# Reordering of the GpSimd residual base, the ScalarE normalised-row copies and the last batch's routing work across four engines

A Trainium2 kernel in raw Bass, reviewed for correctness before it was run.

## The reference

~~~python
import numpy as np
import jax
import jax.numpy as jnp
def _softmax(x, axis=-1):
    return jax.nn.softmax(x, axis=axis)
def _gelu(x):
    return jax.nn.gelu(x, approximate=True)
def _silu(x):
    return jax.nn.silu(x)
def _sigmoid(x):
    return jax.nn.sigmoid(x)
def _layernorm(x, axis=-1, eps=1e-05):
    m = jnp.mean(x, axis=axis, keepdims=True)
    v = jnp.var(x, axis=axis, keepdims=True)
    return (x - m) / jnp.sqrt(v + eps)
def _scatter_add(tgt, idx, src, axis=0):
    return tgt.at[idx].add(src)
def _segment_sum(src, seg, n):
    return jax.ops.segment_sum(src, seg, n)
kernel_name = 'mk_seq_preln_d1_jaxref_r8_0cb931'
def setup_inputs(seed: int=0):
    np.random.seed(seed)
    _w = jnp.asarray
    def _L0_attn_setup():
        import jax, jax.numpy as jnp
        import numpy as np
        DIM = 128
        STATE = 128
        BATCH, SEQ = (4, 512)
        key = jax.random.key(seed)
        ks = jax.random.split(key, 12)
        s = 1.0 / np.sqrt(DIM)
        s4 = 1.0 / np.sqrt(DIM // 4)
        ss = 1.0 / np.sqrt(STATE)
        inp = {'x': jax.random.normal(ks[0], (BATCH, SEQ, DIM), dtype=jnp.float32), 'W_B': jax.random.uniform(ks[1], (DIM, STATE), minval=-s, maxval=s), 'b_B': jax.random.uniform(ks[2], (STATE,), minval=-s, maxval=s), 'W_C': jax.random.uniform(ks[3], (DIM, STATE), minval=-s, maxval=s), 'b_C': jax.random.uniform(ks[4], (STATE,), minval=-s, maxval=s), 'W_dt1': jax.random.uniform(ks[5], (DIM, DIM // 4), minval=-s, maxval=s), 'b_dt1': jax.random.uniform(ks[6], (DIM // 4,), minval=-s, maxval=s), 'W_dt2': jax.random.uniform(ks[7], (DIM // 4, STATE), minval=-s4, maxval=s4), 'b_dt2': jnp.full((STATE,), -4.0, dtype=jnp.float32), 'omega_base': jax.random.normal(ks[8], (STATE,)) * 0.1, 'D': jnp.ones((DIM,), dtype=jnp.float32), 'W_out': jax.random.uniform(ks[9], (STATE, DIM), minval=-ss, maxval=ss), 'b_out': jax.random.uniform(ks[10], (DIM,), minval=-ss, maxval=ss)}
        return inp
    _L0_attn_in = _L0_attn_setup()
    def _L0_ffn_setup():
        import jax, jax.numpy as jnp
        import numpy as np
        NUM_EXPERTS = 8
        TOP_K = 2
        FIXED_IDX = 0
        D_MODEL = 128
        D_FF = 512
        B, S = (4, 256)
        def _route(flat_x, Wr):
            logits = flat_x @ Wr.T
            probs = jax.nn.softmax(logits.astype(jnp.float32), axis=-1).astype(flat_x.dtype)
            fixed_probs = probs[:, FIXED_IDX:FIXED_IDX + 1]
            remaining = probs[:, 1:]
            other_probs, other_local = jax.lax.top_k(remaining, TOP_K - 1)
            other_idx = other_local + 1
            topk_idx = jnp.concatenate([jnp.full((flat_x.shape[0], 1), FIXED_IDX, dtype=jnp.int32), other_idx], axis=1)
            topk_probs = jnp.concatenate([fixed_probs, other_probs], axis=1)
            topk_probs = topk_probs / jnp.clip(topk_probs.sum(axis=-1, keepdims=True), 1e-09)
            gates = jnp.sum(jax.nn.one_hot(topk_idx, NUM_EXPERTS, dtype=topk_probs.dtype) * topk_probs[..., None], axis=1)
            return gates
        key = jax.random.key(seed)
        ks = jax.random.split(key, 5)
        scale_r = 1.0 / np.sqrt(D_MODEL)
        return {'x': jax.random.normal(ks[0], (B, S, D_MODEL), dtype=jnp.float32), 'Wr': jax.random.normal(ks[1], (NUM_EXPERTS, D_MODEL), dtype=jnp.float32) * scale_r, 'W1': jax.random.normal(ks[2], (NUM_EXPERTS, D_FF, D_MODEL), dtype=jnp.float32) * scale_r, 'W2': jax.random.normal(ks[3], (NUM_EXPERTS, D_MODEL, D_FF), dtype=jnp.float32) * (1.0 / np.sqrt(D_FF)), 'W3': jax.random.normal(ks[4], (NUM_EXPERTS, D_FF, D_MODEL), dtype=jnp.float32) * scale_r}
    _L0_ffn_in = _L0_ffn_setup()
    _d = {'L0_attn_x': _L0_attn_in['x'], 'L0_attn_W_B': _L0_attn_in['W_B'], 'L0_attn_b_B': _L0_attn_in['b_B'], 'L0_attn_W_C': _L0_attn_in['W_C'], 'L0_attn_b_C': _L0_attn_in['b_C'], 'L0_attn_W_dt1': _L0_attn_in['W_dt1'], 'L0_attn_b_dt1': _L0_attn_in['b_dt1'], 'L0_attn_W_dt2': _L0_attn_in['W_dt2'], 'L0_attn_b_dt2': _L0_attn_in['b_dt2'], 'L0_attn_omega_base': _L0_attn_in['omega_base'], 'L0_attn_D': _L0_attn_in['D'], 'L0_attn_W_out': _L0_attn_in['W_out'], 'L0_attn_b_out': _L0_attn_in['b_out'], 'L0_ffn_Wr': _L0_ffn_in['Wr'], 'L0_ffn_W1': _L0_ffn_in['W1'], 'L0_ffn_W2': _L0_ffn_in['W2'], 'L0_ffn_W3': _L0_ffn_in['W3']}
    _x0 = _d['L0_attn_x']
    _d['L0_attn_x'] = jax.random.normal(jax.random.fold_in(jax.random.key(seed), 1), (4, 512, 128), dtype=_x0.dtype)
    del _x0
    return _d
def reference(L0_attn_x, L0_attn_W_B, L0_attn_b_B, L0_attn_W_C, L0_attn_b_C, L0_attn_W_dt1, L0_attn_b_dt1, L0_attn_W_dt2, L0_attn_b_dt2, L0_attn_omega_base, L0_attn_D, L0_attn_W_out, L0_attn_b_out, L0_ffn_Wr, L0_ffn_W1, L0_ffn_W2, L0_ffn_W3):
    def _L0_attn_ref(x, W_B, b_B, W_C, b_C, W_dt1, b_dt1, W_dt2, b_dt2, omega_base, D, W_out, b_out):
        import jax, jax.numpy as jnp
        import numpy as np
        DIM = 128
        STATE = 128
        BATCH, SEQ = (4, 512)
        Bm = x @ W_B + b_B
        Cm = x @ W_C + b_C
        dt = jax.nn.softplus((x @ W_dt1 + b_dt1) @ W_dt2 + b_dt2)
        omega = omega_base * dt
        phi = jnp.cumsum(omega, axis=1)
        content = Bm * x[..., :STATE]
        cphi, sphi = (jnp.cos(phi), jnp.sin(phi))
        memory_real = jnp.cumsum(content * cphi, axis=1)
        memory_imag = jnp.cumsum(content * sphi, axis=1)
        retrieved = Cm * (memory_real * cphi + memory_imag * sphi)
        y = retrieved @ W_out + b_out + D * x
        return y
    def _L0_ffn_ref(x, Wr, W1, W2, W3):
        import jax, jax.numpy as jnp
        import numpy as np
        NUM_EXPERTS = 8
        TOP_K = 2
        FIXED_IDX = 0
        D_MODEL = 128
        D_FF = 512
        B, S = (4, 256)
        def _route(flat_x, Wr):
            logits = flat_x @ Wr.T
            probs = jax.nn.softmax(logits.astype(jnp.float32), axis=-1).astype(flat_x.dtype)
            fixed_probs = probs[:, FIXED_IDX:FIXED_IDX + 1]
            remaining = probs[:, 1:]
            other_probs, other_local = jax.lax.top_k(remaining, TOP_K - 1)
            other_idx = other_local + 1
            topk_idx = jnp.concatenate([jnp.full((flat_x.shape[0], 1), FIXED_IDX, dtype=jnp.int32), other_idx], axis=1)
            topk_probs = jnp.concatenate([fixed_probs, other_probs], axis=1)
            topk_probs = topk_probs / jnp.clip(topk_probs.sum(axis=-1, keepdims=True), 1e-09)
            gates = jnp.sum(jax.nn.one_hot(topk_idx, NUM_EXPERTS, dtype=topk_probs.dtype) * topk_probs[..., None], axis=1)
            return gates
        batch, seq, d_model = x.shape
        flat_x = x.reshape(batch * seq, d_model)
        gates = _route(flat_x, Wr)
        out = jnp.zeros_like(flat_x)
        for e in range(NUM_EXPERTS):
            h = jax.nn.silu(flat_x @ W1[e].T) * (flat_x @ W3[e].T)
            out = out + gates[:, e:e + 1] * (h @ W2[e].T)
        return out.reshape(batch, seq, d_model)
    x = L0_attn_x
    x = x + _L0_attn_ref(_layernorm(x, axis=-1), L0_attn_W_B, L0_attn_b_B, L0_attn_W_C, L0_attn_b_C, L0_attn_W_dt1, L0_attn_b_dt1, L0_attn_W_dt2, L0_attn_b_dt2, L0_attn_omega_base, L0_attn_D, L0_attn_W_out, L0_attn_b_out)
    x = x + _L0_ffn_ref(_layernorm(x, axis=-1), L0_ffn_Wr, L0_ffn_W1, L0_ffn_W2, L0_ffn_W3)
    return x
_drawn_inputs = setup_inputs
def setup_inputs(seed=0):
    import zlib
    import numpy as np
    out = dict(_drawn_inputs(seed))
    spreads = {'L0_attn_b_dt2': (-4.0, 0.2), 'L0_attn_D': (1.0, 0.2)}
    factors = {'L0_attn_W_dt1': 6.366,
     'L0_attn_b_dt1': 6.72,
     'L0_attn_W_dt2': 4.269,
     'L0_attn_b_out': 4.36}
    for name, (base, spread) in spreads.items():
        noise = np.random.default_rng([zlib.crc32(name.encode()), seed]).standard_normal(out[name].shape)
        drawn = base * np.exp(spread * noise) if base else spread * noise
        out[name] = jnp.asarray(drawn.astype(out[name].dtype))
    for name, factor in factors.items():
        out[name] = (out[name] * factor).astype(out[name].dtype)
    return out
~~~

## The kernel before

This version passed the check below.

Parts that the change does not touch are left out, as marked.

~~~python
from contextlib import ExitStack
import math
import numpy as np
import concourse.bass as bass
from concourse import mybir
P = 128
F32 = mybir.dt.float32
F32R = mybir.dt.float32r
BF16 = mybir.dt.bfloat16
I32 = mybir.dt.int32
U32 = mybir.dt.uint32
ALU = mybir.AluOpType
ACT = mybir.ActivationFunctionType
AX = mybir.AxisListType
BATCH, SEQ, DIM, DT_RANK = 4, 512, 128, 32
TOKENS = BATCH * SEQ
NT = TOKENS // P
TB = SEQ // P
EXPERTS, FF = 8, 512
NE = EXPERTS - 1
KF = FF // P
TILES = (TOKENS + NE * (P - 1)) // P
REGION = NT
TAIL = TILES - TOKENS // P
SORTED = NE * REGION + TAIL
ROW = DIM + 2
TOKENS_OFF = 2 * TOKENS
EPS = 1e-5
SET_LN_EXP, SET_SILU_SIN = 6, 18
MAGIC = 1.5 * 2.0 ** 23
ZROWS = 2
TWO_PI = 6.283185
def build(nc, x, rows, w_dt, w_att, w_ff, out, scratch):
    with ExitStack() as ctx:
        def sb(name, shape, dt=F32):
            return ctx.enter_context(nc.sbuf_tensor(name, shape, dt))
        def sem(name):
            return ctx.enter_context(nc.semaphore(name))
        bank = [ctx.enter_context(nc.psum_tensor(f"bank{i}", [P, 512], F32)) for i in range(8)]
# ... lines 40 to 48 left out
        turn = sb("turn", [P, 1])
        RANKS_AT = TB * EXPERTS
        half_pi = sb("half_pi", [P, 1])
        row = sb("row", [P, 2, DIM])
        ident = sb("ident", [P, P])
        tri = sb("tri", [P, P], BF16)
        ones_bf = sb("ones_bf", [P, P], BF16)
        zrow = sb("zrow", [P, ZROWS * ROW])
        minus_half = sb("minus_half", [P, NT])
        xt = sb("xt", [P, NT, DIM])
        st = sb("st", [P, NT, 6])
        mv = sb("mv", [P, NT, 2])
        rstd, vpe = sb("rstd", [P, NT]), sb("vpe", [P, NT])
        xn = sb("xn", [P, NT, DIM])
        xnD = sb("xnD", [P, 2, TB, DIM])
        spare = sb("spare", [P, 1])
        xnT = sb("xnT", [P, TOKENS])
        one = sb("one", [P, SEQ])
        x2 = xt
        xn2 = sb("xn2", [P, TB, DIM])
        xn2T = xn[:].rearrange("p j d -> p (j d)")
        xn2S = sb("xn2S", [P, SEQ])
        pay = sb("pay", [P, NT, ROW])
        sil = sb("sil", [P, 2, FF])
        hT0 = sb("hT0", [P, KF, SEQ])
        y0T = sb("y0T", [P, SEQ])
        y0 = xnT[:].rearrange("p (j d) -> p j d", d=DIM)
        ex = sb("ex", [P, NT, EXPERTS + 1])
        eq, pos3 = sb("eq", [P, TB, NE]), sb("pos3", [P, TB, NE])
        oh = sb("oh", [P, NT, NE], BF16)
        seen = sb("seen", [P, NE], BF16)
# ... lines 80 to 94 left out
        SPLIT = 2 * 3 * FF
        HELD = 5
        with ExitStack() as early:
            def eb(name, shape, dt=F32):
                return early.enter_context(nc.sbuf_tensor(name, shape, dt))
# ... lines 100 to 139 left out
        s_out = sem("s_out")
        def batch(t, b):
            return t[:, bass.ds(b * SEQ, SEQ)]
        def tiles(t, b):
            return t[:, bass.ds(b * TB, TB), :]
        def hold(eng):
            eng.wait_ge(c_id, 1)
        scr_tiles = scratch.rearrange("(t p) c -> t p c", p=P)
# ... lines 148 to 150 left out
        def _(sp):
            for b in range(BATCH):
                sp.dma_start(xt[:, b * TB:(b + 1) * TB, :],
                             x[b * SEQ:(b + 1) * SEQ, :].rearrange("(j p) d -> p j d", p=P)).then_inc(s_xb[b], 16)
            sp.dma_start(row[:], rows.partition_broadcast(P)).then_inc(s_v, 16)
            sp.wait_ge(s_w, 16)
            sp.dma_start(w_e0[:], w_ff[:, 0:3 * FF]).then_inc(s_e0, 16)
# ... lines 158 to 162 left out
            sp.dma_start(scratch.rearrange("(p t c) d -> p t (c d)", p=P, c=ZROWS),
                         zrow[:].rearrange("p (o c) -> p o c", o=1).to_broadcast([P, SORTED // ZROWS, ZROWS * ROW])).then_inc(s_zero, 16)
            for e in range(3, EXPERTS):
                sp.wait_ge(w_lo, e - 2)
# ... lines 167 to 172 left out
            for t in range(2):
                load_tile(t, t)
            sp.wait_ge(base_out, BATCH)
            sp.dma_start(out.rearrange("(j p) d -> p j d", p=P), y0).then_inc(s_base, 16)
            with sp.Fori(1, TILES // 2) as i:
                for q in range(2):
                    t = 2 * i + q
# ... lines 180 to 184 left out
        def _(pool):
            pool.memset(ident[:], 0.0).then_inc(c_ones, 1)
            pool.memset(ones_bf[:], 1.0).then_inc(c_ones, 1)
            pool.memset(minus_half[:], -0.5).then_inc(c_ones, 1)
            pool.memset(one[:], 1.0).then_inc(c_ones, 1)
            pool.wait_ge(c_ones, 4)
            pool.affine_select(out=ident[:], in_=ident[:], compare_op=ALU.not_equal, fill=1.0, base=0,
                               pattern=[[-1, P]], channel_multiplier=1).then_inc(c_id, 1)
            pool.affine_select(out=tri[:], in_=ones_bf[:], compare_op=ALU.is_ge, fill=0.0, base=-1,
                               pattern=[[1, P]], channel_multiplier=-1).then_inc(c_pool, 1)
            pool.memset(half_pi[:], math.pi / 2).then_inc(c_pool, 1)
            pool.memset(zrow[:], 0.0).then_inc(zeros_set, 1)
            for b in range(BATCH):
                of = slice(b * TB, (b + 1) * TB)
                pool.wait_ge(ln1_var, b + 1)
                pool.tensor_tensor(rstd[:, of], vpe[:, of], minus_half[:, of], ALU.pow).then_inc(ln1_rstd, 1)
            pool.iota(eidx[:], pattern=[[0, TB], [1, NE]], base=0, channel_multiplier=0,
                      allow_small_or_imprecise_dtypes=True).then_inc(c_pool, 1)
            pool.iota(starts[:], pattern=[[REGION, NE]], base=0, channel_multiplier=0,
                      allow_small_or_imprecise_dtypes=True).then_inc(c_pool, 1)
            pool.iota(tno[:], pattern=[[1, TILES], [0, NE]], base=0, channel_multiplier=0,
                      allow_small_or_imprecise_dtypes=True).then_inc(c_pool, 1)
            pool.iota(pay[:, :, DIM + 1:DIM + 2], pattern=[[P, NT], [0, 1]], base=-TOKENS_OFF, channel_multiplier=1,
                      allow_small_or_imprecise_dtypes=True).then_inc(tok_set, 1)
            pool.wait_ge(c_pool, 5)
            pool.tensor_copy(seen[:], starts[:]).then_inc(seen_set, 1)
            pool.tensor_scalar(magic_starts[:], starts[:], MAGIC, None, ALU.add).then_inc(seen_set, 1)
            pool.wait_ge(s_v, 16)
            pool.wait_ge(xn_ready, BATCH)
            with pool.Fori(0, BATCH // 2) as i:
                for q in range(2):
                    b = 2 * i + q
                    pool.tensor_tensor(xnD[:, q, :, :], tiles(xn, b), row[:, 0:1, :].to_broadcast([P, TB, DIM]), ALU.mult).then_inc(pstep, 1)
                    flat = tiles(xt, b)
                    pool.tensor_tensor(flat, flat, row[:, 1:2, :].to_broadcast([P, TB, DIM]), ALU.add).then_inc(pstep, 1)
                    pool.wait_ge(pstep, 2 * b + 2)
                    pool.tensor_tensor(spare[:], minus_half[:, 0:1], minus_half[:, 0:1], ALU.mult)
                    pool.tensor_tensor(flat, flat, xnD[:, q, :, :], ALU.add).then_inc(base_done, 1)
            def low_parts(e):
                pool.wait_ge(w_hi, e)
                pool.tensor_tensor(wx[:, e - 1, 1, :], stage[:, (e - 1) % 2, :],
                                   wx[:, e - 1, 0, :].bitcast(F32), ALU.subtract).then_inc(w_lo, 1)
            def sort_rows(b):
                pool.wait_ge(pay_gate, b + 1)
                pool.wait_ge(pay_done, b + 1)
                pool.wait_ge(pos_ready, b + 1)
                for j in range(b * TB, (b + 1) * TB):
                    pool.indirect_dma_start(scratch, bass.IndirectOffsetOnAxis(pos_i[:, j:j + 1], 0),
                                            pay[:, j, :], None).then_inc(s_sort, 16)
            def turned_contents(b):
                pool.wait_ge(cont_done, b + 1)
                pool.wait_ge(sin_done, b + 1)
                if b:
                    pool.wait_ge(mi_done, b)
                    pool.wait_ge(ret_done, b)
                pool.tensor_tensor(csn[:], batch(cont, b), sn[:], ALU.mult).then_inc(csn_done, 1)
                pool.wait_ge(cos_done, b + 1)
                pool.tensor_tensor(cc[:], batch(cont, b), cs[:], ALU.mult).then_inc(cc_done, 1)
            def retrieved_sin(b):
                pool.wait_ge(mi_done, b + 1)
                pool.tensor_tensor(mis[:], mi[:], sn[:], ALU.mult).then_inc(mis_done, 1)
            turned_contents(0)
            retrieved_sin(0)
            low_parts(1)
            turned_contents(1)
            for b, experts in enumerate(((2, 3), (4,), (5,), (6, 7))):
                pool.wait_ge(ln2_var, b + 1)
                pool.tensor_tensor(rstd[:, 0:TB], vpe[:, 0:TB], minus_half[:, 0:TB], ALU.pow).then_inc(ln2_rstd, 1)
                if b == 1:
                    pool.wait_ge(tok_set, 1)
                    pool.wait_ge(s_zero, 16)
                if b == 0:
                    retrieved_sin(1)
                elif b + 1 < BATCH:
                    turned_contents(b + 1)
                    retrieved_sin(b + 1)
                if b:
                    sort_rows(b - 1)
                for e in experts:
                    low_parts(e)
            sort_rows(BATCH - 1)
            pool.wait_ge(s_base, 16)
            for t in range(TILES):
                pool.wait_ge(dtok, t + 1)
                pool.wait_ge(dy, t + 1)
                pool.indirect_dma_start(out, bass.IndirectOffsetOnAxis(ytok[:, t:t + 1], 0),
                                        ys[:, t * DIM:(t + 1) * DIM], None, bounds_check=TOKENS - 1,
                                        oob_is_err=False, compute_op=ALU.add).then_inc(s_out, 16)
            pool.wait_ge(s_out, 16 * TILES)
        @block.scalar
        def _(act):
            act.dma_start(wd[:], w_dt).then_inc(s_wd, 16)
            act.dma_start(wa[:], w_att).then_inc(s_w, 16)
            def load_table(which):
                act.add_instruction(mybir.InstLoadActFuncSet(
                    name=nc.get_next_instruction_name(), act_func_set_id=which, ins=[], outs=[]))
            load_table(SET_LN_EXP)
            act.wait_ge(wdt_mm, 1)
            act.activation(wdt[:], bank[6][:, 0:DIM], ACT.Copy).then_inc(wdt_sb, 1)
            def keep_turned(b):
                act.wait_ge(xn_T, b + 1)
                act.activation(batch(xnT, b), bank[4 * (b % 2)][:], ACT.Copy).then_inc(xnT_ready, 1)
            def softplus(b):
                act.wait_ge(dt_mm, b + 1)
                act.wait_ge(bdt_sb, 1)
                act.activation(r_abs[:], bank[DT_BANK[b]][:], ACT.Abs, bias=bdt[:, 0:1]).then_inc(abs_done, 1)
                act.wait_ge(abs_done, b + 1)
                act.activation(batch(r_log, b), r_abs[:], ACT.Exp, scale=-1.0).then_inc(exp_done, 1)
                act.wait_ge(exp_done, b + 1)
                act.activation(batch(r_log, b), batch(r_log, b), ACT.Ln, bias=1.0).then_inc(log_done, 1)
            keep_turned(0)
            keep_turned(1)
# ... lines 297 to 300 left out
            softplus(2)
            softplus(3)
            load_table(SET_SILU_SIN)
            def phase(b, first=False):
                act.wait_ge(nf_done, b + 1)
                if not first:
                    act.wait_ge(ret_done, b)
                act.activation(naf[:], nf[:], ACT.Abs).then_inc(naf_done, 1)
                act.activation(sn[:], nf[:], ACT.Sin, scale=-TWO_PI).then_inc(sin_done, 1)
                act.wait_ge(naf_done, b + 1)
                act.activation(cs[:], naf[:], ACT.Sin, scale=-TWO_PI, bias=half_pi[:, 0:1]).then_inc(cos_done, 1)
            def high_parts(e):
                q = (e - 1) % 2
                act.wait_ge(s_st[q], 16 * ((e + 1) // 2))
                act.activation(wx[:, e - 1, 0, :], stage[:, q, :], ACT.Copy).then_inc(w_hi, 1)
            def keep_norm(b, first=False):
                hold(act)
                act.wait_ge(xn2_done, b + 1)
                act.activation(tiles(pay, b)[:, :, 0:DIM], xn2[:], ACT.Copy).then_inc(pay_done, 1)
                hold(act)
                act.wait_ge(xn2_T, b + 1)
                act.activation(batch(xn2T, b), bank[5][:], ACT.Copy).then_inc(xn2T_ready, 1)
                if not first:
                    act.wait_ge(lg_mm, b)
                act.activation(xn2S[:], bank[5][:], ACT.Copy).then_inc(xn2S_ready, 1)
            def silu0(b, k, first=False):
                act.wait_ge(h_mm, KF * b + k + 1)
                if not first or k >= 2:
                    act.wait_ge(h_done, KF * b + k - 1)
                act.activation(sil[:, k % 2, :], bank[2 * (k % 2)][:], ACT.Silu).then_inc(sil_done, 1)
            def keep_y0(b):
                act.wait_ge(down0_mm, KF * (b + 1))
                if b:
                    act.wait_ge(y0_T, b)
                act.activation(y0T[:], bank[DOWN0_BANK[b]][:], ACT.Copy).then_inc(y0T_ready, 1)
            def exponentials(b):
                load_table(SET_LN_EXP)
                act.wait_ge(z_ready, b + 1)
                act.activation(tiles(ex, b), tiles(ex, b), ACT.Exp).then_inc(rt_exp, 1)
                load_table(SET_SILU_SIN)
            act.wait_ge(c_pool, 2)
            phase(0, True)
            high_parts(1)
            high_parts(2)
            phase(1)
            high_parts(3)
            keep_norm(0, True)
            exponentials(0)
            high_parts(4)
            for b in range(1, BATCH):
                if b + 1 < BATCH:
                    phase(b + 1)
                silu0(b - 1, 0, b == 1)
                silu0(b - 1, 1, b == 1)
                keep_norm(b)
                silu0(b - 1, 2, b == 1)
                silu0(b - 1, 3, b == 1)
                exponentials(b)
                keep_y0(b - 1)
                if b + 4 < EXPERTS:
                    high_parts(b + 4)
            for k in range(KF):
                silu0(BATCH - 1, k)
            keep_y0(BATCH - 1)
            def turn_x(t, q, i, first=False):
                hold(act)
                act.wait_ge(xs_T, t + 1)
                act.wait_ge(s_xs[q], 16 * (i + 1))
                if not first:
                    act.wait_ge(dh_mm, t - 1)
                act.activation(xh[:, q, :], bank[5][:, 0:P], ACT.Copy).then_inc(xh_ready, 1)
                act.activation(gt[:, bass.ds(t, 1)], xs[:, q, DIM:DIM + 1], ACT.Copy).then_inc(dgate, 1)
            def high_h(t, q, first=False):
                act.wait_ge(dh_T, t + 1)
                if not first:
                    act.wait_ge(dy_mm, t - 1)
                act.activation(hh[:, q, :], bank[4 + 2 * q][:], ACT.Copy).then_inc(hh_ready, 1)
            def silu(t, q, first=False):
                act.wait_ge(dh1_mm, t + 1)
                if not first:
                    act.wait_ge(dh, t - 1)
                act.activation(sil[:, q, :], bank[2 * q][:], ACT.Silu).then_inc(dsil, 1)
            def keep_y(t, q):
                hold(act)
                act.wait_ge(dy_mm, t + 1)
                act.wait_ge(dgate, t + 1)
                act.activation(ys[:, bass.ds(t * DIM, DIM)], bank[7][:, 0:DIM], ACT.Copy,
                               scale=gt[:, bass.ds(t, 1)]).then_inc(dy, 1)
            turn_x(0, 0, 0, True)
# ... lines 390 to 413 left out
        def _(pe):
# ... lines 415 to 419 left out
            def turn(b):
                pe.wait_ge(xn_ready, b + 1)
                if b >= 2:
                    pe.wait_ge(xnT_ready, b - 1)
                for j in range(TB):
                    last = pe.transpose(bank[4 * (b % 2)][:, j * P:(j + 1) * P], xn[:, b * TB + j, :], ident[:])
                last.then_inc(xn_T, 1)
            def project_dt(b):
                pe.wait_ge(xnT_ready, b + 1)
                mm(bank[DT_BANK[b]][:], wdt[:], batch(xnT, b), start=True, stop=True).then_inc(dt_mm, 1)
            def project_b(b):
                pe.wait_ge(s_w, 16)
                if b >= 2:
                    pe.wait_ge(abs_done, b - 1)
                    pe.wait_ge(pos_done, b - 1)
                mm(bank[B_BANK[b]][:], wB, batch(xnT, b), start=True, stop=True).then_inc(b_mm, 1)
            def project_c(b):
                mm(bank[5][:], wC, batch(xnT, b), start=True, stop=True).then_inc(c_mm, 1)
            turn(0)
            turn(1)
            pe.wait_ge(wdt_sb, 1)
            pe.wait_ge(bdt_sb, 1)
            project_dt(0)
            turn(2)
            project_dt(1)
            project_b(0)
            turn(3)
            project_dt(2)
            project_b(1)
            project_dt(3)
            project_b(2)
            project_b(3)
            pe.wait_ge(abs_done, BATCH)
            pe.wait_ge(pos_done, BATCH)
            project_c(0)
            def out_proj(b, first=False):
                pe.wait_ge(ret_done, b + 1)
                if not first:
                    pe.wait_ge(x2_done, b)
                for j in range(TB):
                    last = mm(bank[4][:, j * DIM:(j + 1) * DIM], ret[:, j * P:(j + 1) * P], wO, start=True, stop=True)
                last.then_inc(y_mm, 1)
            def turn2(b, first=False):
                pe.wait_ge(xn2_done, b + 1)
                pe.wait_ge(ret_done, b + 1)
                for j in range(TB):
                    last = pe.transpose(bank[5][:, j * P:(j + 1) * P], xn2[:, j, :], ident[:])
                last.then_inc(xn2_T, 1)
            def logits(b, first=False):
                pe.wait_ge(xn2S_ready, b + 1)
                if not first:
                    pe.wait_ge(z_ready, b)
                    pe.wait_ge(rank_read, b)
                for j in range(TB):
                    last = mm(bank[6][:, j * EXPERTS:(j + 1) * EXPERTS], xn2S[:, j * P:(j + 1) * P], wR, start=True, stop=True)
                last.then_inc(lg_mm, 1)
            def hidden0(b, k):
                if b or k >= 2:
                    pe.wait_ge(h_done, KF * b + k - 1)
                pair = 2 * (k % 2)
                mm(bank[pair][:], w_e0[:, k * P:(k + 1) * P], batch(xn2T, b), start=True, stop=True)
                mm(bank[pair + 1][:], w_e0[:, FF + k * P:FF + (k + 1) * P], batch(xn2T, b), start=True, stop=True).then_inc(h_mm, 1)
            def down0(b, k):
                pe.wait_ge(h_done, KF * b + k + 1)
                if k == 0:
                    if b == BATCH - 1:
                        pe.wait_ge(x2_done, BATCH)
                    elif b:
                        pe.wait_ge(base_out, b)
                mm(bank[DOWN0_BANK[b]][:], w_e0[:, 2 * FF + k * DIM:2 * FF + (k + 1) * DIM], hT0[:, k, :],
                   start=(k == 0), stop=(k == KF - 1)).then_inc(down0_mm, 1)
            def turn_y0(b):
                pe.wait_ge(y0T_ready, b + 1)
                for j in range(TB):
                    last = pe.transpose(bank[DOWN0_BANK[b]][:, j * P:(j + 1) * P], y0T[:, j * P:(j + 1) * P], ident[:])
                last.then_inc(y0_T, 1)
            def ranks(b):
                pe.wait_ge(oh_done, b + 1)
                pe.wait_ge(z_ready, b + 1)
# ... lines 499 to 502 left out
                at = RANKS_AT
                past = seen[:].rearrange("p (o e) -> p o e", o=1).to_broadcast([P, TB, NE])
                mm(bank[6][:, at:at + TB * NE], tri[:], tiles(oh, b), start=True, stop=False)
                mm(bank[6][:, at:at + TB * NE], ones_bf[:], past, start=False, stop=False)
                for j in range(TB - 1):
                    after = oh[:, b * TB + j:b * TB + j + 1, :].to_broadcast([P, TB - 1 - j, NE])
                    last = mm(bank[6][:, at + (j + 1) * NE:at + TB * NE], ones_bf[:], after, start=False, stop=(j == TB - 2))
                if b == BATCH - 1:
                    at += TB * NE
                    mm(bank[6][:, at:at + NE], ones_bf[:], seen[:], start=True, stop=False)
                    for j in range(TB):
                        last = mm(bank[6][:, at:at + NE], ones_bf[:], oh[:, b * TB + j, :], start=False, stop=(j == TB - 1))
                last.then_inc(rank_mm, 1)
            out_proj(0, True)
# ... lines 517 to 519 left out
            pe.wait_ge(s_e0, 16)
            pe.wait_ge(cont_done, BATCH)
            for b in range(1, BATCH):
                out_proj(b)
                if b >= 2:
                    turn_y0(b - 2)
                hidden0(b - 1, 0)
                ranks(b - 1)
                hidden0(b - 1, 1)
                turn2(b)
                down0(b - 1, 0)
                hidden0(b - 1, 2)
                logits(b)
                if b + 1 < BATCH:
                    project_c(b + 1)
                down0(b - 1, 1)
                hidden0(b - 1, 3)
                down0(b - 1, 2)
                down0(b - 1, 3)
            b = BATCH - 1
            hidden0(b, 0)
            ranks(b)
            turn_y0(b - 1)
            hidden0(b, 1)
            for k in range(KF):
                down0(b, k)
                if k + 2 < KF:
                    hidden0(b, k + 2)
            def turn_x(t, q, i, first=False):
                pe.wait_ge(s_xs[q], 16 * (i + 1))
                if not first:
                    pe.wait_ge(xl_ready, t)
                pe.transpose(bank[5][:, 0:P], xs[:, q, 0:DIM], ident[:]).then_inc(xs_T, 1)
            PARTS = ((0, 0), (1, 0), (0, 1))
            def weights(e, part, at, n):
                return wx[:, bass.ds(e, 1), part, at:at + n].rearrange("p o n -> p (o n)")
            def up(bk, m, e, t, q):
                for n, (low, part) in enumerate(PARTS):
                    last = mm(bank[bk][:], (xh, xl)[low][:, q, :], weights(e, part, m * FF, FF), start=(n == 0), stop=(n == 2))
                return last
            def expert(t):
                return pe.value_load(expert_of[0:1, bass.ds(t, 1)], min_val=0, max_val=NE - 1)
            def turn_h(t, q, first=False):
                pe.wait_ge(dh, t + 1)
                if not first:
                    pe.wait_ge(hl_ready, t - 1)
                for k in range(KF):
                    last = pe.transpose(bank[4 + 2 * q][:, k * P:(k + 1) * P], hN[:, q, k * P:(k + 1) * P], ident[:])
                last.then_inc(dh_T, 1)
            def down(t, q, first=False):
                e = expert(t)
                pe.wait_ge(hl_ready, t + 1)
                if first:
                    pe.wait_ge(base_out, BATCH)
                else:
                    pe.wait_ge(dy, t)
                n = 0
# ... lines 577 to 613 left out
        def _(dve):
# ... lines 615 to 631 left out
            def normalise(b):
                dve.wait_ge(ln1_rstd, b + 1)
                for j in range(b * TB, (b + 1) * TB):
                    last = dve.tensor_scalar(xn[:, j, :], xt[:, j, :], mv[:, j, 0:1], rstd[:, j:j + 1],
                                             ALU.subtract, ALU.mult)
                last.then_inc(xn_ready, 1)
            def positive(b):
                dve.wait_ge(abs_done, b + 1)
                dve.tensor_scalar(batch(r_pos, b), bank[DT_BANK[b]][:], bdt[:, 0:1], 0.0, ALU.add, ALU.max).then_inc(pos_done, 1)
            def contents(b):
                dve.wait_ge(b_mm, b + 1)
                dve.scalar_tensor_tensor(out=batch(cont, b), in0=bank[B_BANK[b]][:], scalar=vec[:, 0:1], in1=batch(xnT, b),
                                         op0=ALU.add, op1=ALU.mult).then_inc(cont_done, 1)
            statistics1(0)
            statistics1(1)
# ... lines 647 to 650 left out
            dve.wait_ge(s_w, 16)
            dve.tensor_tensor(bdt[:], bank[6][:, DIM:DIM + 1], vec[:, 2:3], ALU.add).then_inc(bdt_sb, 1)
            dve.tensor_scalar(turn[:], vec[:, 3:4], 1.0 / (2.0 * math.pi), None, ALU.mult).then_inc(c_dve, 1)
            statistics1(3)
            normalise(2)
# ... lines 656 to 667 left out
            def memory_sin(b):
                dve.wait_ge(csn_done, b + 1)
                if b:
                    dve.wait_ge(mis_done, b)
                dve.tensor_tensor_scan(mi[:], one[:], csn[:], 0.0, ALU.mult, ALU.add).then_inc(mi_done, 1)
            def memory_cos(b):
                dve.wait_ge(cc_done, b + 1)
                link(dve.tensor_tensor_scan(mr[:], one[:], cc[:], 0.0, ALU.mult, ALU.add))
            def retrieve(b):
# ... lines 677 to 682 left out
                dve.scalar_tensor_tensor(out=ret[:], in0=bank[5][:], scalar=vec[:, 1:2], in1=mr[:],
                                         op0=ALU.add, op1=ALU.mult).then_inc(ret_done, 1)
            def residual(b):
                dve.wait_ge(y_mm, b + 1)
                dve.wait_ge(base_done, b + 1)
                dve.tensor_tensor(tiles(x2, b), bank[4][:].rearrange("p (j d) -> p j d", j=TB), tiles(xt, b),
                                  ALU.add).then_inc(x2_done, 1)
                dve.wait_ge(x2_done, b + 1)
                for j in range(TB):
# ... lines 692 to 694 left out
            def normalise2(b):
                dve.wait_ge(ln2_rstd, b + 1)
                if b:
                    dve.wait_ge(xn2_T, b)
                    dve.wait_ge(pay_done, b)
                for j in range(TB):
# ... lines 701 to 705 left out
            def choose(b):
                dve.wait_ge(lg_mm, b + 1)
                lg = bank[6][:, 0:TB * EXPERTS].rearrange("p (j e) -> p j e", j=TB)
                chosen = lg[:, :, 1:EXPERTS]
# ... lines 710 to 713 left out
                link(dve.scalar_tensor_tensor(out=eq[:], in0=eq[:], scalar=-16.0, in1=eidx[:], op0=ALU.mult, op1=ALU.add))
                dve.tensor_tensor(tiles(ex, b)[:, :, 0:EXPERTS], lg, over(mx8, EXPERTS), ALU.subtract).then_inc(z_ready, 1)
                link(dve.tensor_reduce(mn[:], eq[:], AX.X, ALU.min))
                dve.tensor_tensor(tiles(oh, b), eq[:], over(mn, NE), ALU.is_equal).then_inc(oh_done, 1)
            def positions(b):
                dve.wait_ge(rank_mm, b + 1)
                rank = bank[6][:, RANKS_AT:RANKS_AT + TB * NE].rearrange("p (j e) -> p j e", j=TB)
                dve.tensor_tensor(pos3[:], rank, tiles(oh, b), ALU.mult).then_inc(rank_read, 1)
                dve.wait_ge(rank_read, b + 1)
                link(dve.tensor_reduce(pos[:], pos3[:], AX.X, ALU.add))
                dve.tensor_copy(pos_i[:, b * TB:(b + 1) * TB], pos[:]).then_inc(pos_ready, 1)
            def count_seen(b):
                link(dve.tensor_reduce(seen_b[:], tiles(oh, b).rearrange("p j e -> p e j"), AX.X, ALU.add))
                dve.tensor_tensor(seen[:], seen[:], seen_b[:], ALU.add).then_inc(seen_done, 1)
            def gates(b):
                dve.wait_ge(rt_exp, b + 1)
                exb = tiles(ex, b)
# ... lines 731 to 739 left out
                dve.tensor_tensor(tiles(pay, b)[:, :, DIM:DIM + 1].rearrange("p j o -> p (j o)"), two[1], gs[:],
                                  ALU.mult).then_inc(pay_gate, 1)
                link(dve.tensor_tensor(g0[:, b * TB:(b + 1) * TB], two[0], gs[:], ALU.mult))
            def hidden0(b, k):
                dve.wait_ge(sil_done, KF * b + k + 1)
                if b:
                    dve.wait_ge(down0_mm, KF * (b - 1) + k + 1)
                dve.tensor_tensor(hT0[:, k, :], sil[:, k % 2, :], bank[2 * (k % 2) + 1][:], ALU.mult).then_inc(h_done, 1)
            def add_expert0(b):
                dve.wait_ge(y0_T, b + 1)
                for j in range(TB):
# ... lines 751 to 777 left out
            for b in range(1, BATCH):
                more = b + 1 < BATCH
                if more:
                    phases(b + 1)
                residual(b)
                gates(b - 1)
                if b >= 2:
                    add_expert0(b - 2)
                hidden0(b - 1, 0)
                normalise2(b)
                positions(b - 1)
                count_seen(b - 1)
                if more:
                    memory_sin(b + 1)
                hidden0(b - 1, 1)
                if more:
                    memory_cos(b + 1)
                hidden0(b - 1, 2)
                if more:
                    retrieve(b + 1)
                choose(b)
                hidden0(b - 1, 3)
            b = BATCH - 1
            hidden0(b, 0)
            positions(b)
            at = RANKS_AT + TB * NE
            link(dve.tensor_scalar(ntile[:], bank[6][:, at:at + NE], 1.0 / P, (P - 1.0) / P - 0.5 + 0.5 / P, ALU.mult, ALU.add))
            link(dve.tensor_scalar(ntile[:], ntile[:], MAGIC, None, ALU.add))
            link(dve.tensor_tensor(ntile[:], ntile[:], magic_starts[:], ALU.subtract))
            gates(b)
            link(dve.tensor_tensor_scan(tends[:], one[:, 0:NE], ntile[:], 0.0, ALU.mult, ALU.add))
            ends, skips = (t[:].rearrange("p (o e) -> p o e", o=1).to_broadcast([P, TILES, NE]) for t in (tends, spare_tiles))
            dve.tensor_scalar(spare_tiles[:], ntile[:], -1.0, float(REGION), ALU.mult, ALU.add)
            link(dve.tensor_tensor(tcmp[:], tno[:], ends, ALU.is_ge))
            link(dve.tensor_reduce(texp[:], tcmp[:], AX.X, ALU.add))
            dve.tensor_scalar(expert_of[:], texp[:], NE - 1.0, None, ALU.min).then_inc(experts_ready, 1)
            link(dve.tensor_tensor(tcmp[:], tcmp[:], skips, ALU.mult))
            link(dve.tensor_reduce(tskip[:], tcmp[:], AX.X, ALU.add))
            dve.tensor_tensor(place_of[:], tskip[:], tno[:, :, 0:1].rearrange("p t o -> p (t o)"), ALU.add).then_inc(places_ready, 1)
            add_expert0(b - 1)
            for k in range(1, KF):
                hidden0(b, k)
            add_expert0(b)
            def token(t, q, i):
                dve.wait_ge(s_xs[q], 16 * (i + 1))
                dve.tensor_scalar(ytok[:, bass.ds(t, 1)], xs[:, q, DIM + 1:DIM + 2], float(TOKENS_OFF), None,
                                  ALU.add).then_inc(dtok, 1)
            def low_x(t, q, first=False):
                dve.wait_ge(xh_ready, t + 1)
                if not first:
                    dve.wait_ge(dh_mm, t - 1)
                dve.tensor_tensor(xl[:, q, :], bank[5][:, 0:P], xh[:, q, :].bitcast(F32), ALU.subtract).then_inc(xl_ready, 1)
            def low_h(t, q, first=False):
                dve.wait_ge(hh_ready, t + 1)
                if not first:
                    dve.wait_ge(dy_mm, t - 1)
                dve.tensor_tensor(hl[:, q, :], bank[4 + 2 * q][:], hh[:, q, :].bitcast(F32), ALU.subtract).then_inc(hl_ready, 1)
            def hidden(t, q, first=False):
                dve.wait_ge(dsil, t + 1)
                dve.wait_ge(dh_mm, t + 1)
                if not first:
                    dve.wait_ge(dh_T, t - 1)
                dve.tensor_tensor(hN[:, q, :], sil[:, q, :], bank[2 * q + 1][:], ALU.mult).then_inc(dh, 1)
            for t in range(2):
                token(t, t, 0)
# ... lines 843 to 851 left out
            hidden(2, 0)
            with dve.Fori(1, TILES // 2 - 1) as i:
                for q in (1, 0):
                    t = 2 * i + 2 - q
# ... lines 856 to 863 left out
_OUT = (BATCH, SEQ, DIM)
def kernel(**a):
# ... lines 866 to 884 left out
    for name, v in put.items():
        v = np.ascontiguousarray(v)
        arrays[name + "_in"] = v
        args.append(nc.dram_tensor(name + "_in", v.shape, mybir.dt.from_np(v.dtype), kind="ExternalInput").ap())
    out = nc.dram_tensor("out_0", [TOKENS, DIM], F32, kind="ExternalOutput").ap()
    scratch = nc.dram_tensor("sorted_rows", [SORTED * P, ROW], F32, kind="Internal").ap()
# ... lines 891 to 894 left out
~~~

## The change

The change shortens the path from the last batch's routing to the expert tiles. GpSimd computes the residual base batch by batch as each normalised batch arrives, instead of in one loop that waits for all four, and splits expert 7's weights after the last sort has been issued. ScalarE hands the transposed rows to the router first. For the last batch the ranks, positions and gates run before the shared expert's remaining blocks, so the final row sort starts earlier.

~~~diff
--- before.py
+++ after.py
@@ -60,9 +60,8 @@
         mv = sb("mv", [P, NT, 2])
         rstd, vpe = sb("rstd", [P, NT]), sb("vpe", [P, NT])
         xn = sb("xn", [P, NT, DIM])
         xnD = sb("xnD", [P, 2, TB, DIM])
-        spare = sb("spare", [P, 1])
         xnT = sb("xnT", [P, TOKENS])
         one = sb("one", [P, SEQ])
         x2 = xt
         xn2 = sb("xn2", [P, TB, DIM])
@@ -209,18 +208,15 @@
             pool.wait_ge(c_pool, 5)
             pool.tensor_copy(seen[:], starts[:]).then_inc(seen_set, 1)
             pool.tensor_scalar(magic_starts[:], starts[:], MAGIC, None, ALU.add).then_inc(seen_set, 1)
             pool.wait_ge(s_v, 16)
-            pool.wait_ge(xn_ready, BATCH)
-            with pool.Fori(0, BATCH // 2) as i:
-                for q in range(2):
-                    b = 2 * i + q
-                    pool.tensor_tensor(xnD[:, q, :, :], tiles(xn, b), row[:, 0:1, :].to_broadcast([P, TB, DIM]), ALU.mult).then_inc(pstep, 1)
-                    flat = tiles(xt, b)
-                    pool.tensor_tensor(flat, flat, row[:, 1:2, :].to_broadcast([P, TB, DIM]), ALU.add).then_inc(pstep, 1)
-                    pool.wait_ge(pstep, 2 * b + 2)
-                    pool.tensor_tensor(spare[:], minus_half[:, 0:1], minus_half[:, 0:1], ALU.mult)
-                    pool.tensor_tensor(flat, flat, xnD[:, q, :, :], ALU.add).then_inc(base_done, 1)
+            def base(b):
+                pool.wait_ge(xn_ready, b + 1)
+                xb, wide = tiles(xt, b), [P, TB, DIM]
+                pool.tensor_tensor(xnD[:, b % 2, :, :], tiles(xn, b), row[:, 0:1, :].to_broadcast(wide), ALU.mult).then_inc(pstep, 1)
+                pool.tensor_tensor(xb, xb, row[:, 1:2, :].to_broadcast(wide), ALU.add).then_inc(pstep, 1)
+                pool.wait_ge(pstep, 2 * b + 2)
+                pool.tensor_tensor(xb, xb, xnD[:, b % 2, :, :], ALU.add).then_inc(base_done, 1)
             def low_parts(e):
                 pool.wait_ge(w_hi, e)
                 pool.tensor_tensor(wx[:, e - 1, 1, :], stage[:, (e - 1) % 2, :],
                                    wx[:, e - 1, 0, :].bitcast(F32), ALU.subtract).then_inc(w_lo, 1)
@@ -242,13 +238,16 @@
                 pool.tensor_tensor(cc[:], batch(cont, b), cs[:], ALU.mult).then_inc(cc_done, 1)
             def retrieved_sin(b):
                 pool.wait_ge(mi_done, b + 1)
                 pool.tensor_tensor(mis[:], mi[:], sn[:], ALU.mult).then_inc(mis_done, 1)
+            base(0)
+            base(1)
             turned_contents(0)
             retrieved_sin(0)
+            base(2)
             low_parts(1)
             turned_contents(1)
-            for b, experts in enumerate(((2, 3), (4,), (5,), (6, 7))):
+            for b, experts in enumerate(((2, 3), (4,), (5,), (6,))):
                 pool.wait_ge(ln2_var, b + 1)
                 pool.tensor_tensor(rstd[:, 0:TB], vpe[:, 0:TB], minus_half[:, 0:TB], ALU.pow).then_inc(ln2_rstd, 1)
                 if b == 1:
                     pool.wait_ge(tok_set, 1)
@@ -259,11 +258,14 @@
                     turned_contents(b + 1)
                     retrieved_sin(b + 1)
                 if b:
                     sort_rows(b - 1)
+                if b == 0:
+                    base(3)
                 for e in experts:
                     low_parts(e)
             sort_rows(BATCH - 1)
+            low_parts(7)
             pool.wait_ge(s_base, 16)
             for t in range(TILES):
                 pool.wait_ge(dtok, t + 1)
                 pool.wait_ge(dy, t + 1)
@@ -312,21 +314,19 @@
             def high_parts(e):
                 q = (e - 1) % 2
                 act.wait_ge(s_st[q], 16 * ((e + 1) // 2))
                 act.activation(wx[:, e - 1, 0, :], stage[:, q, :], ACT.Copy).then_inc(w_hi, 1)
-            def keep_norm(b, first=False):
-                hold(act)
+            def keep_norm(b):
+                act.wait_ge(xn2_T, b + 1)
+                if b:
+                    act.wait_ge(lg_mm, b)
+                act.activation(xn2S[:], bank[5][:], ACT.Copy).then_inc(xn2S_ready, 1)
+                act.activation(batch(xn2T, b), bank[5][:], ACT.Copy).then_inc(xn2T_ready, 1)
                 act.wait_ge(xn2_done, b + 1)
                 act.activation(tiles(pay, b)[:, :, 0:DIM], xn2[:], ACT.Copy).then_inc(pay_done, 1)
-                hold(act)
-                act.wait_ge(xn2_T, b + 1)
-                act.activation(batch(xn2T, b), bank[5][:], ACT.Copy).then_inc(xn2T_ready, 1)
-                if not first:
-                    act.wait_ge(lg_mm, b)
-                act.activation(xn2S[:], bank[5][:], ACT.Copy).then_inc(xn2S_ready, 1)
-            def silu0(b, k, first=False):
+            def silu0(b, k):
                 act.wait_ge(h_mm, KF * b + k + 1)
-                if not first or k >= 2:
+                if b or k >= 2:
                     act.wait_ge(h_done, KF * b + k - 1)
                 act.activation(sil[:, k % 2, :], bank[2 * (k % 2)][:], ACT.Silu).then_inc(sil_done, 1)
             def keep_y0(b):
                 act.wait_ge(down0_mm, KF * (b + 1))
@@ -343,20 +343,24 @@
             high_parts(1)
             high_parts(2)
             phase(1)
             high_parts(3)
-            keep_norm(0, True)
+            keep_norm(0)
             exponentials(0)
             high_parts(4)
             for b in range(1, BATCH):
                 if b + 1 < BATCH:
                     phase(b + 1)
-                silu0(b - 1, 0, b == 1)
-                silu0(b - 1, 1, b == 1)
+                silu0(b - 1, 0)
+                silu0(b - 1, 1)
                 keep_norm(b)
-                silu0(b - 1, 2, b == 1)
-                silu0(b - 1, 3, b == 1)
-                exponentials(b)
+                silu0(b - 1, 2)
+                if b + 1 < BATCH:
+                    silu0(b - 1, 3)
+                    exponentials(b)
+                else:
+                    exponentials(b)
+                    silu0(b - 1, 3)
                 keep_y0(b - 1)
                 if b + 4 < EXPERTS:
                     high_parts(b + 4)
             for k in range(KF):
@@ -433,8 +437,10 @@
                     pe.wait_ge(abs_done, b - 1)
                     pe.wait_ge(pos_done, b - 1)
                 mm(bank[B_BANK[b]][:], wB, batch(xnT, b), start=True, stop=True).then_inc(b_mm, 1)
             def project_c(b):
+                if b:
+                    pe.wait_ge(xn2T_ready, b)
                 mm(bank[5][:], wC, batch(xnT, b), start=True, stop=True).then_inc(c_mm, 1)
             turn(0)
             turn(1)
             pe.wait_ge(wdt_sb, 1)
@@ -533,13 +539,14 @@
                 if b + 1 < BATCH:
                     project_c(b + 1)
                 down0(b - 1, 1)
                 hidden0(b - 1, 3)
+                if b == BATCH - 1:
+                    ranks(b)
                 down0(b - 1, 2)
                 down0(b - 1, 3)
             b = BATCH - 1
             hidden0(b, 0)
-            ranks(b)
             turn_y0(b - 1)
             hidden0(b, 1)
             for k in range(KF):
                 down0(b, k)
@@ -795,17 +802,20 @@
                 hidden0(b - 1, 2)
                 if more:
                     retrieve(b + 1)
                 choose(b)
+                if b == BATCH - 1:
+                    positions(b)
+                    gates(b)
                 hidden0(b - 1, 3)
             b = BATCH - 1
             hidden0(b, 0)
-            positions(b)
             at = RANKS_AT + TB * NE
             link(dve.tensor_scalar(ntile[:], bank[6][:, at:at + NE], 1.0 / P, (P - 1.0) / P - 0.5 + 0.5 / P, ALU.mult, ALU.add))
             link(dve.tensor_scalar(ntile[:], ntile[:], MAGIC, None, ALU.add))
             link(dve.tensor_tensor(ntile[:], ntile[:], magic_starts[:], ALU.subtract))
-            gates(b)
+            add_expert0(b - 1)
+            hidden0(b, 1)
             link(dve.tensor_tensor_scan(tends[:], one[:, 0:NE], ntile[:], 0.0, ALU.mult, ALU.add))
             ends, skips = (t[:].rearrange("p (o e) -> p o e", o=1).to_broadcast([P, TILES, NE]) for t in (tends, spare_tiles))
             dve.tensor_scalar(spare_tiles[:], ntile[:], -1.0, float(REGION), ALU.mult, ALU.add)
             link(dve.tensor_tensor(tcmp[:], tno[:], ends, ALU.is_ge))
@@ -813,10 +823,9 @@
             dve.tensor_scalar(expert_of[:], texp[:], NE - 1.0, None, ALU.min).then_inc(experts_ready, 1)
             link(dve.tensor_tensor(tcmp[:], tcmp[:], skips, ALU.mult))
             link(dve.tensor_reduce(tskip[:], tcmp[:], AX.X, ALU.add))
             dve.tensor_tensor(place_of[:], tskip[:], tno[:, :, 0:1].rearrange("p t o -> p (t o)"), ALU.add).then_inc(places_ready, 1)
-            add_expert0(b - 1)
-            for k in range(1, KF):
+            for k in range(2, KF):
                 hidden0(b, k)
             add_expert0(b)
             def token(t, q, i):
                 dve.wait_ge(s_xs[q], 16 * (i + 1))
~~~

## The check

The check is the build for the chip, then a run in the instruction-level simulator with its race detector on. The run must end, and the outputs must be finite and agree with the reference within bounds. The ways it can end:

A. it passes
B. a data race: two accesses to the same memory (SBUF, PSUM or DRAM) that nothing orders, a PSUM bank conflict among them
C. a semaphore race: a wait that different increments can meet, or an increment or clear that is not ordered with a wait and can change what the wait sees
D. deadlock or hang: instructions wait on each other for ever, whether the build finds the cycle, the simulator stops, or the run times out
E. NaN or inf turns up in an output or on the way
F. wrong values: finite, but they differ from the reference by more than the check allows
G. a read of memory that was never written or still holds another tile's data, or an access out of bounds
H. the build refuses the kernel: no space, an operand or instruction that the hardware rules do not allow, or a check of the builder such as low-precision accumulation
I. the chip stops the program with an error

## The review, before the run

**Bank 5 and `xn2T`.** ScalarE now fills `xn2S` before `xn2T`. Of the two copies `logits(b)` waits only on `xn2S_ready`, so that wait no longer shows that the second read of bank 5 has ended or that `xn2T` is written.

The next writer of bank 5 is `project_c(b+1)`, which now has `pe.wait_ge(xn2T_ready, b)`, meaning batch b is kept. `turn2(b+1)` follows it and waits for `ret_done`.

`hidden0` has no wait of its own on `xn2T`. For batches 0 to 2 the preceding `project_c(1..3)` supplies it. The call for batch 1 must lie in the omitted lines after `out_proj(0, True)`.

Batch 3 has no `project_c(4)`, so another chain is needed. `hidden0(3,0)` waits `h_done >= 11`, which is DVE `hidden0(2,2)`. That waits `sil_done >= 11`, which is `silu0(2,2)`, issued on ScalarE after `keep_norm(3)`. The Trainium skill (PSUM page) calls the ScalarE queue strict FIFO, and the old code relied on the same completion order. The chain also covers the first expert transpose into bank 5.

**`xn2T` over `xn`.** Batch b overwrites `xn` batch b, which `base(b)` reads. `base_done` b+1 precedes `residual(b)`, `xn2_done`, `turn2(b)` and then the copy. The late `base(3)` reads another slice than `keep_norm(0)` writes.

**GpSimd base.** `pstep` gains 2 per batch and the third operation waits for 2b+2. That is 2, 4, 6 and 8, in call order. The same-engine semaphore wait orders the third operation behind the first two, so the dropped `spare` operation carried no ordering.

`base(2)` reuses `xnD[:, 0]` after `base(1)` waited `pstep >= 4`, which lies behind `base(0)`'s last read. `xn_ready` b+1 covers every DVE read of `xt` batch b before the in-place add.

`residual(3)` needs `base_done` 4. `base(3)` sits behind `retrieved_sin(1)`, which needs only `mi_done` 2. There is no cycle.

**Last batch, deadlock.**
- PE reaches `ranks(3)` after `hidden0(2,3)`, which needs `h_done` 10; DVE gives that before `choose(3)`.
- `ranks(3)` needs `oh_done` 4 and `z_ready` 4, both from `choose(3)`, which needs only `lg_mm` 4 from the earlier `logits(3)`.
- DVE `positions(3)` needs `rank_mm` 4. `gates(3)` needs `rt_exp` 4, and ScalarE runs `exponentials(3)` before `silu0(2,3)`, so neither waits on the postponed DVE `hidden0(2,3)`.
- DVE `hidden0(2,3)` then needs `sil_done` 12. `down0(2,3)`, `keep_y0(2)`, `turn_y0(2)` and `add_expert0(2)` follow in that order.
- DVE `hidden0(3,1)` needs `sil_done` 14 and `down0_mm` 10; both arrive. The remaining loop is `range(2, KF)`, so all four blocks run once.

**Bank 6.** `ranks(3)` writes columns 32 to 66 after `choose(3)` has finished with the logits. `logits(3)` already waited `rank_read` 3. The tile-count read still follows `positions(3)`'s wait on `rank_mm`. Expert `turn_h` for q=1 needs `dh` from later DVE work.

**Other buffers.** `seen` holds batches 0 to 2, since `count_seen(2)` precedes `choose(3)`. `xn2` is protected by `xn2_T` and `pay_done` in `normalise2`. `sort_rows(3)` keeps its three waits. `hold` waited on `c_id`, set once early, so its removal loses no needed order. The helper signatures match every visible call.

**Least trusted place.** `low_parts(7)` now follows `sort_rows(BATCH - 1)`. SP needs `w_lo` only up to 5, so nothing stalls there. The expert matmuls must wait for `w_lo` 7 directly, because the path through the sort does not cover it. That wait would be in omitted PE lines. An explicit wait is the natural form, since PE also needs `wx`'s high parts, but it cannot be quoted.

Numerics: the operations and their operand order are the same. SBUF use shrinks by one small tensor.

A 0.85, B 0.07, C 0.01, D 0.03, E 0.005, F 0.015, G 0.01, H 0.01, I 0.00
Forecast: A

## The result

The version passed the check.

## An earlier try

An earlier version of this change failed with a data race:

~~~text
PsumBankConflict: PSUM bank conflict (core 0): PE WRITE(bank5) and the earlier Activation READ(bank5) both use PSUM bank 5, partitions 0-31, and nothing orders them: the earlier instruction is Activation instruction #30 and engine PE is only synchronized with Activation instructions through #29. Two engines may not access one 2048-byte PSUM bank within the same 32-partition quadrant at the same time, reads included and whether or not their bytes overlap (here partitions 0-127 on Activation and 0-127 on PE): the bank is one single-ported RAM per partition and the hardware does not arbitrate. On trn2 the NEFF runs to completion and NRT reports TRAINIUM_NC_ERROR_TYPE_PSUM_COLLISION (NRT_EXEC_COMPLETED_WITH_ERR, code 1004), a colliding read can return corrupted data and a colliding Activation or DVE write is mostly dropped; measured for every pairing of a PE write, an Activation read or write and a DVE read or write in one block, clean across quadrants and across banks. Order the two with a semaphore wait, or put them on different banks. (neuron-cc's scheduler fences such pairs, in a pass concourse does not run; Tile serializes the accesses to each PSUM bank.)
[cut]
~~~

From that version to this one:

~~~diff
--- before.py
+++ after.py
@@ -432,18 +432,20 @@
                 pe.wait_ge(xnT_ready, b + 1)
                 mm(bank[DT_BANK[b]][:], wdt[:], batch(xnT, b), start=True, stop=True).then_inc(dt_mm, 1)
             def project_b(b):
                 pe.wait_ge(s_w, 16)
                 if b >= 2:
                     pe.wait_ge(abs_done, b - 1)
                     pe.wait_ge(pos_done, b - 1)
                 mm(bank[B_BANK[b]][:], wB, batch(xnT, b), start=True, stop=True).then_inc(b_mm, 1)
             def project_c(b):
+                if b:
+                    pe.wait_ge(xn2T_ready, b)
                 mm(bank[5][:], wC, batch(xnT, b), start=True, stop=True).then_inc(c_mm, 1)
             turn(0)
             turn(1)
             pe.wait_ge(wdt_sb, 1)
             pe.wait_ge(bdt_sb, 1)
             project_dt(0)
             turn(2)
             project_dt(1)
             project_b(0)
~~~

## Which parts matter

Each of these was run through the same check:

- the change without its part at lines 316 to 347 (from `def keep_norm(b, first=False):`) of the kernel before: was refused by the build ("ValueError: I-522: sem-ge-imm wait on semaphore #160 (h_done) compares with -1, which the hardware reads as unsigned 4294967295. A wait value must be between 0 and 2147483647. /   line 903, in kernel: r = _run(nc, [arrays], core_ids=[0])")

## Why

**Bank 5 and the two copies.** The old `keep_norm` filled `xn2T` first and raised `xn2S_ready` with the second copy. One PE wait, `pe.wait_ge(xn2S_ready, b + 1)` in `logits`, then covered both reads of bank 5. The new one raises `xn2S_ready` with the first copy, so that wait leaves the `xn2T` copy uncovered.

The earlier try decides what this costs. It lacked only the two lines that `project_c` gained, and the tool reported a PE write of bank 5 against an Activation read, with PE synchronized one Activation instruction short. That fits the `xn2T` copy being the read left open. This version puts `pe.wait_ge(xn2T_ready, b)` in front of the write in `project_c`, and it passed.

By reading, the same wait also guards `hidden0(b)`, which reads `batch(xn2T, b)` without a wait of its own: `project_c(b + 1)` comes first for batches 0 to 2, where the call `project_c(1)` must lie in the omitted lines. Whether the earlier try also had that race is not run; the tool text ends at the bank.

**Batch 3, which has no later `project_c`.** `hidden0(3, 0)` waits for `h_done` 4·3 + 0 − 1 = 11. That is DVE `hidden0(2, 2)`, which waits for `sil_done` 11, raised by `silu0(2, 2)`. ScalarE issues that after `keep_norm(3)`. By reading there is a second cover: PE issues `down0(2, 3)` before `hidden0(3, 0)`, and it waits for `h_done` 12, which goes back to `silu0(2, 3)`, also issued after `keep_norm(3)`.

**No cycle from the new wait.** In PE order, `turn2(b - 1)` precedes `project_c(b)`. ScalarE's copy needs `xn2_T` b and `lg_mm` b − 1, both from earlier PE work.

**Guards that lost their flag.** `silu0` now tests `if b or k >= 2`, and its callers no longer pass `first`. The run with the old definitions kept was refused because a wait on `h_done` compared with −1. That is KF·0 + 0 − 1, from `silu0(0, 0)` with no flag. It shows that definition and calls must change together; it says nothing about the order of the copies.

**GpSimd base.** Each `base(b)` adds 2 to `pstep` before `pool.wait_ge(pstep, 2 * b + 2)`, giving 2, 4, 6 and 8 in call order. `base(2)` reuses `xnD` half 0 after `base(1)` waited for 4, which also lies behind the call to `base(0)`. The `spare` operation is not needed for the check.

**Last batch.** On PE, `ranks(3)` needs `oh_done` and `z_ready` 4 from `choose(3)`, whose one printed wait is on `lg_mm` 4 from the earlier `logits(3)`. On ScalarE, `exponentials(3)` now precedes `silu0(2, 3)`. DVE `gates(3)` can therefore get `rt_exp` 4 while DVE `hidden0(2, 3)` is still to come. With the old ScalarE order, `silu0(2, 3)` would need only `h_mm` 12 and `h_done` 10, so by reading that order would delay the gates rather than stop them (not run).

**Not settled.** `low_parts(7)` now follows the last sort, and the sort does not order the expert matmuls behind `w_lo` 7. The pass suggests that another order exists; the line that gives it is not printed. No run isolates the base, the last-batch moves or the late split, and no timing is shown.

## On a chip

No run on a chip is shown. The Trainium skill's PSUM page says that two engines on one bank and quadrant are not arbitrated and raise an error with wrong data, so on a chip bank 5 rests on the semaphore waits in the code and the in-order queues they rely on. Whether the new order is faster there rests on nothing shown.

## The review in hindsight

The forecast was right. The deciding step was its first one: "that wait no longer shows that the second read of bank 5 has ended or that `xn2T` is written". It then looked for the next writer of the bank and found the new wait in `project_c`. The earlier try failed at that same bank when the wait was missing.

It also noticed that the wait does not cover the last batch, and closed that gap with numbers: `h_done` 11, `sil_done` 11, `silu0(2,2)` after `keep_norm(3)`.

The place it trusted least, `low_parts(7)`, did not fail, and it said that the needed line could not be quoted. The place with a failure on record was the bank it opened with.

On signatures it said only that they "match every visible call". The refused run shows what a mismatch between definition and calls costs: with the old definition, `silu0(0, 0)` gives the −1 in one step, while the version reviewed skips that wait. That is a thin spot, not an error.

## What to carry to other kernels

When two copies out of one PSUM bank swap places, check which of them the consumer's wait counts: a wait on the first says nothing about the second, and the next writer of the bank must be ordered behind every reader. Look separately at the final trip, where the call that carries that wait may not exist. When a `first` flag is replaced by a test on the index, compute the smallest wait value for every call, because a wait on −1 is refused by the build.
